# A change to a kernel

A Trainium2 kernel in raw Bass. Each change is traced through the code before it is run; then its result is given, and at the end why.

## The inputs

The reference program's inputs, by name, type and shape:

~~~text
x: float32 [10000, 768]
src: int32 [20000]
dst: int32 [20000]
L0_gnn_W0: float32 [768, 768]
L0_gnn_al0: float32 [12, 64]
L0_gnn_ar0: float32 [12, 64]
L0_gnn_b0: float32 [768]
L0_gnn_W1: float32 [768, 768]
L0_gnn_al1: float32 [12, 64]
L0_gnn_ar1: float32 [12, 64]
L0_gnn_b1: float32 [768]
L0_gnn_W2: float32 [768, 768]
L0_gnn_al2: float32 [1, 768]
L0_gnn_ar2: float32 [1, 768]
L0_gnn_b2: float32 [768]
L1_gnn_W1: float32 [1024, 768]
L1_gnn_att_src1: float32 [8, 128]
L1_gnn_att_dst1: float32 [8, 128]
L1_gnn_b1: float32 [1024]
L1_gnn_W2: float32 [768, 1024]
L1_gnn_att_src2: float32 [1, 768]
L1_gnn_att_dst2: float32 [1, 768]
L1_gnn_b2: float32 [768]
~~~

## The kernel

This version passes the check below. Parts that the changes do not touch are left out, as marked.

~~~python
from contextlib import ExitStack
import concourse.bass as bass
from concourse import mybir
ALU = mybir.AluOpType
ACT = mybir.ActivationFunctionType
F32 = mybir.dt.float32
I32 = mybir.dt.int32
AX = mybir.AxisListType.X
P = 128
NODES = 10000
TILES = (NODES + P - 1) // P
ROWS = TILES * P
EDGES = 20000
EC = (EDGES + P - 1) // P
EPAD = EC * P
D = 768
DW = 1024
# ... lines 18 to 22 left out
RSQRT_BITS = 0x5F3759DF
BUCKETS = 8
RING = 4
# ... lines 26 to 32 stand in the diff
        self.din, self.heads, self.dim = din, heads, dim
        self.out = heads * dim
        self.kc = din // P
        self.groups = 2 if self.out == D else 3
        self.width = -(-(self.out + 2 * heads) // (2 * self.groups)) * 2 * self.groups
        self.cols = self.width // self.groups
        self.eps, self.residual = eps, residual
LAYERS = [Layer(D, 12, 64, 1e-30, True), Layer(D, 12, 64, 1e-30, True), Layer(D, 1, 768, 1e-30, True),
          Layer(D, 8, 128, 1e-16, False), Layer(DW, 1, 768, 1e-16, False)]
AFTER = ["elu", "elu", "norm_x", "relu", "norm_y"]
class Tile:
    def __init__(self, t, par, use):
        self.t, self.par, self.use = t, par, use
# ... lines 46 to 62 left out
            body(Tile(i * 2 + (peel + k), par, i + (peel + k) // 2))
    for t in range(peel + 2 * pairs, TILES):
        body(Tile(t, t % 2, t // 2))
# ... lines 66 to 72 stand in the diff
        def sem(name):
            return ctx.enter_context(nc.semaphore(name))
        z_dram = [nc.dram_tensor(f"z{a}_rows", (ROWS, L.width), F32).ap() for a, L in enumerate(LAYERS)]
        y_dram = nc.dram_tensor("y_rows", (ROWS, D), F32).ap()
        node_tab = nc.dram_tensor("node_tab", (ROWS, ROW), I32).ap()
        place_tab = nc.dram_tensor("place_tab", (ROWS, ROW), I32).ap()
        w_sb = [sb(f"w{a}", [P, L.kc, L.width]) for a, L in enumerate(LAYERS)]
        near = sb("near", [P, 2, 4, ZMAX])
        acc = sb("acc", [P, 2, DW])
        expo = sb("expo", [P, DW])
# ... lines 83 to 89 stand in the diff
        ones = sb("ones", [P, P])
        dst_i = sb("dst_i", [P, 3, EC], I32)
        src_i = sb("src_i", [P, 3, EC], I32)
# ... lines 93 to 100 left out
        rank_i = sb("rank_i", [P, 2, TILES], I32)
        stage = sb("stage", [P, RING, ROW + 1], I32)
        idx_tab = sb("idx_tab", [P, TILES, 4], I32)
# ... lines 104 to 110 stand in the diff
        gslot = sb("gslot", [P, 2])
        gfar = sb("gfar", [P, 2])
# ... lines 113 to 116 left out
        relus = expo
# ... lines 118 to 124 left out
        w_s = sb("w_s", [P, 4, 12])
# ... lines 126 to 129 left out
        xw_s = sb("xw_s", [P, 4, 12])
        xslot = sb("xslot", [P, 2])
# ... lines 132 to 140 left out
        most = scans[:, 0:2, :].rearrange("p q c -> p (q c)")
# ... lines 142 to 146 left out
        etmp = acc[:, 1, 0:EC]
        wprod = acc[:, 0, :]
        zps = ctx.enter_context(nc.psum_tensor("zps", [P, 2, 3, 512], F32))
        tps = ctx.enter_context(nc.psum_tensor("tps", [P, 1024], F32))
        edges_in = sem("edges_in")
        consts_in = sem("consts_in")
        rows_in = sem("rows_in")
        w_in = [sem(f"w_in{a}") for a in range(5)]
        x_in = [sem(f"x_in{i}") for i in range(2)]
        z0_out = [sem(f"z0_out{i}") for i in range(2)]
        bias_in = sem("bias_in")
        fchain = sem("fchain")
        slot_chain = sem("slot_chain")
        nchain = sem("nchain")
# ... lines 161 to 168 left out
        achain = sem("achain")
# ... lines 170 to 184 left out
        tables_ready = sem("tables_ready")
        waits_met = sem("waits_met")
        cleared = sem("cleared")
        gathered = [sem(f"gathered{i}") for i in range(2)]
        rows_used = sem("rows_used")
        dif_ready = sem("dif_ready")
# ... lines 191 to 197 stand in the diff
        acc_ready = sem("acc_ready")
        elu_ready = sem("elu_ready")
        rstd_ready = sem("rstd_ready")
        h_ready = sem("h_ready")
        normed_ready = sem("normed_ready")
        turned = sem("turned")
        hT_ready = sem("hT_ready")
# ... lines 205 to 207 left out
        y_out = [sem(f"y_out{i}") for i in range(2)]
        block = ctx.enter_context(nc.Block())
        def alone(eng):
            eng.sem_inc(waits_met, 1)
# ... lines 212 to 216 left out
        def _(sp):
            for k in range(3):
                sp.dma_start(dst_i[:, k, :], dst_ext[k:k + EPAD].rearrange("(p c) -> p c", c=EC)).then_inc(edges_in, 16)
                sp.dma_start(src_i[:, k, :], src_ext[k:k + EPAD].rearrange("(p c) -> p c", c=EC)).then_inc(edges_in, 16)
            sp.dma_start(edge_i[:], edge_no).then_inc(edges_in, 16)
            sp.dma_start(ident[:], ident_in).then_inc(consts_in, 16)
            sp.dma_start(before[:], before_in).then_inc(consts_in, 16)
            sp.dma_start(node_tab, node_rows).then_inc(rows_in, 16)
            def load_weights(a):
                L = LAYERS[a]
# ... lines 227 to 239 stand in the diff
                             zout[:, T.par, 0:LAYERS[0].width]).then_inc(z0_out[T.par], 16)
            def move(T):
                if not (isinstance(T.t, int) and T.t < 2):
                    sp.wait_ge(mm_done, T.t - 1)
                sp.dma_start(hT[:, T.par, 0:D], x_tiles[bass.ds(T.t, 1)].rearrange("t p n -> (t p) n")).then_inc(x_in[T.par], 16)
                if not (isinstance(T.t, int) and T.t < 2):
                    store_z0(T.back(2))
# ... lines 247 to 255 stand in the diff
                L = LAYERS[a]
                for g in range(L.groups):
                    for c in range(L.kc):
                        mm = pe.matmul(zps[:, T.par, g, 0:L.cols], hT[:, T.par, c * P:(c + 1) * P],
# ... lines 260 to 262 left out
            def first_layer(T):
                pe.wait_ge(x_in[T.par], (T.use + 1) * 16)
# ... lines 265 to 267 left out
            pe.wait_ge(consts_in, 32)
# ... lines 269 to 286 left out
            pe.matmul(tps[:, 512:512 + BUCKETS], ones[:], counts[:, 0, :], start=True, stop=True).then_inc(counts_summed, 1)
# ... lines 288 to 291 left out
            pe.transpose(tps[0:TILES, 0:P], len_tab[:, :, 0], ident[:]).then_inc(lens_turned, 1)
            pe.wait_ge(most_ready, 1)
            pe.transpose(tps[0:1, 512:512 + TILES], most[0:TILES, 0:1], ident[0:TILES, 0:TILES]).then_inc(most_turned, 1)
            pe.wait_ge(tables_ready, 1)
            for a in range(1, 5):
                L = LAYERS[a]
                base = (a - 1) * TILES
# ... lines 299 to 305 stand in the diff
                def multiply(T):
                    pe.wait_ge(hT_ready, T.t + base + 1)
# ... lines 308 to 316 left out
        def _(act):
            def take_z(a, T):
                L = LAYERS[a]
                act.wait_ge(mm_done, T.t + a * TILES + 1)
                act.activation(zout[:, T.par, 0:L.width].rearrange("p (g n) -> p g n", g=L.groups),
                               zps[:, T.par, 0:L.groups, 0:L.cols], ACT.Copy).then_inc(z_ready, 1)
            def first_layer(T):
                if not (isinstance(T.t, int) and T.t < 2):
                    act.wait_ge(z0_out[T.par], T.use * 16)
                take_z(0, T)
            tile_loop(act, first_layer, 3)
            act.wait_ge(tables_ready, 1)
            for a in range(5):
                L = LAYERS[a]
                norm = AFTER[a].startswith("norm")
                base = a * TILES
                further = act.value_load(sched[0:1, FURTHER:FURTHER + 1], min_val=0, max_val=TILES)
                total = act.value_load(sched[0:1, STEPS + TILES:STEPS + TILES + 1], min_val=0, max_val=EDGES)
                step_base = total * a
                def weigh(T):
                    act.wait_ge(dif_ready, T.t + base + 1)
                    act.activation(p_s[:, T.par, :, 0:L.heads], dif[:, T.par, :, 0:L.heads], ACT.Exp).then_inc(exp_ready, 1)
                def weigh_extra(T):
                    with act.If(further > T.t):
                        n = act.value_load(sched[0:1, bass.ds(T.t, 1)], min_val=1, max_val=EDGES)
                        done = act.value_load(sched[0:1, bass.ds(T.t + STEPS, 1)], min_val=0, max_val=EDGES)
                        with act.Fori(0, n) as j:
# ... lines 344 to 358 stand in the diff
                        for k in range(3):
                            steps = [lambda: act.activation(y2, y, ACT.Square),
                                     lambda: act.activation(vy2, y2, ACT.Copy, scale=v),
                                     lambda: act.activation(c, vy2, ACT.Identity, scale=-0.5, bias=slots[:, 4:5]),
                                     lambda: act.activation(y, c, ACT.Copy, scale=y)]
                            for m, make in enumerate(steps):
                                if k == 2 and m == 3:
                                    make().then_inc(rstd_ready, 1)
                                else:
                                    make().then_inc(achain, 1)
                                    act.wait_ge(achain, at + (4 * k + m + 1))
                def take_h(T):
# ... lines 371 to 381 stand in the diff
                    take_z(a + 1, T)
# ... lines 383 to 390 stand in the diff
                        finish(T)
                    if a < 4:
                        if not (isinstance(T.t, int) and T.t < late):
# ... lines 394 to 405 left out
        def _(pool):
# ... lines 407 to 428 left out
            pool.wait_ge(tables_ready, 1)
            def rows_of(table, target, index, signal):
                pool.indirect_dma_start(
                    out=target, out_offset=None, in_=table,
                    in_offset=bass.IndirectOffsetOnAxis(ap=index, axis=0),
                    bounds_check=ROWS - 1, oob_is_err=False).then_inc(signal, 16)
# ... lines 435 to 438 left out
            for a in range(5):
                L = LAYERS[a]
                norm = AFTER[a].startswith("norm")
                base = a * TILES
                norms = TILES * (1 if a == 4 else 0)
                for i in range(2):
                    if a == 0:
                        pool.wait_ge(z0_out[i], 16 * USES[i])
                    else:
                        pool.wait_ge(z_out[i], 16 * USES[i] * a)
# ... lines 449 to 454 stand in the diff
                def fetch(T):
                    if isinstance(T.t, int) and T.t < 2:
                        if a:
                            pool.wait_ge(rows_used, base)
                    else:
                        pool.wait_ge(rows_used, T.t + base - 1)
                        alone(pool)
                    pool.tensor_copy(gidx[:, T.par, :], idx_tab[:, bass.ds(T.t, 1), :].rearrange("p t k -> p (t k)")).then_inc(gcopied, 1)
                    pool.tensor_copy(glen[:], len_tab[:, bass.ds(T.t, 1), :].rearrange("p t k -> p (t k)")).then_inc(gcopied, 1)
                    pool.tensor_copy(gslot[:], slots[:, 2:4]).then_inc(gcopied, 1)
                    pool.wait_ge(gcopied, (T.t + base + 1) * 3)
                    alone(pool)
                    for k in range(2):
                        rows_of(z_dram[a], near[:, T.par, k, 0:L.width], gidx[:, T.par, k:k + 1], gathered[T.par])
# ... lines 469 to 476 stand in the diff
                        done = pool.value_load(sched[0:1, bass.ds(T.t + STEPS, 1)], min_val=0, max_val=EDGES)
                        with pool.Fori(0, n) as j:
                            g = step_base + done + j
                            pool.tensor_scalar(gfar[:], gslot[:], glen[:, 0:1], float(FAR), ALU.is_ge, ALU.mult).then_inc(gchain, 1)
# ... lines 481 to 491 left out
                            for k in range(2):
                                pool.indirect_dma_start(
                                    out=gsrc[:, k:k + 1], out_offset=None, in_=src_ext.rearrange("(n o) -> n o", o=1),
                                    in_offset=bass.IndirectOffsetOnAxis(ap=gedge[:, k:k + 1], axis=0),
                                    bounds_check=EDGES - 1, oob_is_err=False).then_inc(src_in, 16)
                            pool.wait_ge(src_in, g * 32 + 32)
                            alone(pool)
                            pool.wait_ge(extra_used, free_base + done + j + T.t + 1)
# ... lines 500 to 504 left out
                def spread_z(T):
                    pool.wait_ge(z_ready, T.t + base + TILES + 1)
                    alone(pool)
                    pool.tensor_copy(sidx[:, T.par, :], idx_tab[:, bass.ds(T.t, 1), 0:1].rearrange("p t k -> p (t k)")).then_inc(scopied, 1)
                    pool.wait_ge(scopied, T.t + base + 1)
                    alone(pool)
                    to_rows(z_dram[a + 1], zout[:, T.par, 0:LAYERS[a + 1].width], sidx[:, T.par, :], z_out[T.par])
                def spread_y(T):
                    pool.wait_ge(normed_ready, T.t + norms + 1)
                    alone(pool)
                    pool.tensor_copy(yidx[:, T.par, :], idx_tab[:, bass.ds(T.t, 1), 0:1].rearrange("p t k -> p (t k)")).then_inc(ycopied, 1)
                    pool.wait_ge(ycopied, T.t + norms + 1)
# ... lines 517 to 533 left out
            for i in range(2):
                pool.wait_ge(y_out[i], 16 * 2 * USES[i])
        @block.vector
        def _(dve):
            chained = [0]
            def link(ins):
                ins.then_inc(chain, 1)
                chained[0] += 1
                dve.wait_ge(chain, chained[0])
            link(dve.memset(acc[:], 0.0))
            link(dve.memset(one_row[:], 1.0))
            link(dve.memset(ones[:], 1.0))
            link(dve.memset(carried[:], 0.0))
# ... lines 547 to 552 stand in the diff
                    link(dve.memset(w_sb[a][:, :, used:L.width], 0.0))
            dve.wait_ge(edges_in, 16 * 7)
# ... lines 555 to 589 left out
            def wlink(ins, at):
                ins.then_inc(wchain, 1)
# ... lines 592 to 604 left out
            dve.sem_inc(w_ready, 1)
            def stage_rows(source, ncols, before_cols):
                def column(c, j, turn):
                    if not (isinstance(turn, int) and turn == 0):
                        dve.wait_ge(ring_out[j], turn * 16)
                    dve.tensor_copy(stage[:, j, :], source[:, bass.ds(c, 1), :].rearrange("p t k -> p (t k)")).then_inc(staged, 1)
# ... lines 611 to 644 left out
            link(dve.scalar_tensor_tensor(nrow[:, :, ROW], rank_i[:, 0, :], float(TILES), rank_i[:, 1, :], ALU.mult, ALU.add))
            stage_rows(nrow, TILES, EC)
# ... lines 647 to 652 stand in the diff
                link(dve.tensor_scalar(rank_f[:], nload[:, :, LEN], float(k), float(FAR), ALU.is_le, ALU.mult))
                link(dve.tensor_tensor(idx_tab[:, :, 1 + k], rank_f[:], nload[:, :, SRC + k], ALU.add))
                link(dve.tensor_scalar(mask_tab[:, :, 1 + k], nload[:, :, LEN], float(k), NONE, ALU.is_le, ALU.mult))
# ... lines 656 to 658 left out
            dve.wait_ge(lens_turned, 1)
            dve.tensor_reduce(most[0:TILES, 0:1], tps[0:TILES, 0:P], AX, ALU.max).then_inc(most_ready, 1)
# ... lines 661 to 667 stand in the diff
            link(dve.tensor_copy(sched[0:1, 0:TILES], most[0:1, 0:TILES]))
            link(dve.tensor_scalar(sched[0:1, 0:TILES], sched[0:1, 0:TILES], 1, None, ALU.logical_shift_right))
# ... lines 670 to 681 stand in the diff
            for a in range(5):
                L = LAYERS[a]
# ... lines 684 to 700 stand in the diff
                    product = near[:, T.par, 1, 0:L.out]
                    return [lambda: dve.tensor_tensor(heads_of(product, L), heads_of(rows, L), over_dim(weight, L), ALU.mult),
                            lambda: dve.tensor_tensor(target, target, product, ALU.add)]
# ... lines 704 to 710 stand in the diff
                    def link(ins):
                        ins.then_inc(signal, 1)
                        here[0] += 1
                        dve.wait_ge(signal, start + here[0])
                    return link
# ... lines 716 to 725 stand in the diff
                    link(dve.tensor_tensor(e, rows[:, :, L.out:L.out + H], times(own_er(T), 4), ALU.add))
                    link(dve.scalar_tensor_tensor(e, e, SLOPE, e, ALU.mult, ALU.max))
                    link(dve.tensor_tensor(e, e, mask_tab[:, bass.ds(T.t, 1), :].rearrange("p t k -> p (t k)").unsqueeze(2).to_broadcast([P, 4, H]), ALU.add))
# ... lines 729 to 732 left out
                def sums(T, link):
                    total_ = total_of(T)
                    rows = near[:, T.par]
                    dve.wait_ge(exp_ready, T.t + base + 1)
                    p4 = p_s[:, T.par, :, 0:H]
                    link(dve.scalar_tensor_tensor(half[:, :, 0:H], p4[:, 0:2, :], L.eps / 2, p4[:, 2:4, :], ALU.add, ALU.add))
                    link(dve.tensor_tensor(den[:, 0, 0:H], half[:, 0, 0:H], half[:, 1, 0:H], ALU.add))
                    link(dve.reciprocal(rden[:, 0:H], den[:, 0, 0:H]))
# ... lines 741 to 789 stand in the diff
                    total_, rows = total_of(T), near[:, T.par, 2:4]
                    link = linker(xchain, total * sum(X_LINKS[:a]) + (done + j) * X_LINKS[a], here)
                    dve.wait_ge(extra_in, (step_base + done + j) * 32 + 32)
                    e = xe_s[:, :, 0:H]
                    m0, m1 = m_s[:, T.par, 0:H], xm_s[:, 0:H]
                    link(dve.tensor_scalar(xmask[:], xslot[:], len_tab[:, bass.ds(T.t, 1), 0:1].rearrange("p t k -> p (t k)"), NONE, ALU.is_ge, ALU.mult))
                    link(dve.tensor_scalar(xslot[:], xslot[:], 2.0, None, ALU.add))
                    link(dve.tensor_tensor(e, rows[:, :, L.out:L.out + H], times(own_er(T), 2), ALU.add))
                    link(dve.scalar_tensor_tensor(e, e, SLOPE, e, ALU.mult, ALU.max))
                    link(dve.tensor_tensor(e, e, xmask[:].unsqueeze(2).to_broadcast([P, 2, H]), ALU.add))
                    link(dve.tensor_tensor(m1, xe_s[:, 0, 0:H], m0, ALU.max))
                    link(dve.tensor_tensor(m1, xe_s[:, 1, 0:H], m1, ALU.max))
                    link(dve.tensor_tensor(xdif[:, 0:2, 0:H], e, times(m1, 2), ALU.subtract))
                    dve.tensor_tensor(xdif[:, 2, 0:H], m0, m1, ALU.subtract).then_inc(xdif_ready, 1)
                    dve.wait_ge(xexp_ready, step_base + done + j + 1)
                    link(dve.tensor_copy(m0, m1))
                    link(dve.tensor_tensor(den[:, 1, 0:H], den[:, 0, 0:H], xp_s[:, 2, 0:H], ALU.mult))
                    link(dve.tensor_tensor(rden[:, 0:H], xp_s[:, 0, 0:H], xp_s[:, 1, 0:H], ALU.add))
                    link(dve.tensor_tensor(den[:, 0, 0:H], den[:, 1, 0:H], rden[:, 0:H], ALU.add))
                    link(dve.reciprocal(rden[:, 0:H], den[:, 0, 0:H]))
                    link(dve.tensor_tensor(xw_s[:, 2, 0:H], den[:, 1, 0:H], rden[:, 0:H], ALU.mult))
                    link(dve.tensor_tensor(xw_s[:, 0:2, 0:H], xp_s[:, 0:2, 0:H], times(rden[:, 0:H], 2), ALU.mult))
                    if H == 1:
                        link(dve.tensor_scalar(total_, total_, xw_s[:, 2, 0:1], None, ALU.mult))
                    else:
                        link(dve.tensor_tensor(heads_of(total_, L), heads_of(total_, L), over_dim(xw_s[:, 2, 0:H], L), ALU.mult))
                    for k in range(2):
                        for make in weighted(T, total_, rows[:, k, 0:L.out], xw_s[:, k, 0:H]):
                            link(make())
                    if L.residual or H == 1:
                        link(dve.tensor_scalar(xw_s[:, 3, 0:H], xw_s[:, 2, 0:H], -1.0, 1.0, ALU.mult, ALU.add))
                    if L.residual:
# ... lines 822 to 828 stand in the diff
                def settle(T, link):
# ... lines 830 to 841 stand in the diff
                        alone(dve)
                        mv, guess = mean_var[:, T.par, :], rstd[:, T.par, 0:1]
                        link(dve.bn_aggr(mv, stats[:].rearrange("p g s -> p (g s)")))
# ... lines 845 to 862 stand in the diff
                            dve.wait_ge(turned, T.t + base - 1)
                            if not (isinstance(T.t, int) and T.t < 2):
                                dve.wait_ge(y_out[T.par], T.use * 16)
                        else:
                            dve.wait_ge(y_out[T.par], (T.use + USES[T.par]) * 16)
                        dve.tensor_scalar(h[:, T.par, 0:D], v, mean_var[:, T.par, 0:1], rstd[:, T.par, 0:1].bitcast(F32), ALU.subtract, ALU.mult).then_inc(normed_ready, 1)
                        dve.wait_ge(normed_ready, norms + 1)
                        if a == 2:
                            dve.sem_inc(h_ready, 1)
                def tile(T):
                    here = [0]
                    link = linker(chain, T.t * per_tile[0] + links_before, here)
                    sums(T, link)
# ... lines 876 to 890 stand in the diff
def ring_uses(cols, j):
    return cols // RING + (1 if j < cols % RING else 0)
_WEIGHTS = ["L0_gnn_W0", "L0_gnn_W1", "L0_gnn_W2", "L1_gnn_W1", "L1_gnn_W2"]
_LEFTS = ["L0_gnn_al0", "L0_gnn_al1", "L0_gnn_al2", "L1_gnn_att_src1", "L1_gnn_att_src2"]
_RIGHTS = ["L0_gnn_ar0", "L0_gnn_ar1", "L0_gnn_ar2", "L1_gnn_att_dst1", "L1_gnn_att_dst2"]
_BIASES = ["L0_gnn_b0", "L0_gnn_b1", "L0_gnn_b2", "L1_gnn_b1", "L1_gnn_b2"]
def kernel(**inputs):
# ... lines 898 to 900 left out
    arrays, aps = {}, {}
    nc = bacc.Bacc("TRN2", target_bir_lowering=False, num_devices=1)
    def give(name, a):
        a = np.ascontiguousarray(a)
        arrays["in_" + name] = a
        aps[name] = nc.dram_tensor("in_" + name, a.shape, mybir.dt.from_np(a.dtype), kind="ExternalInput").ap()
# ... lines 907 to 912 left out
    give("dst_ext", np.concatenate([np.full(1, -1, dst.dtype), dst, far]))
    give("src_ext", np.concatenate([src, np.zeros(EPAD - EDGES + 2, src.dtype)]))
    give("edge_no", np.arange(EPAD, dtype=np.int32).reshape(P, EC))
# ... lines 916 to 921 stand in the diff
        w = np.asarray(inputs[name])
        give(name, w.T if name.startswith("L1") else w)
    for name in _LEFTS + _RIGHTS + _BIASES:
        give(name, np.asarray(inputs[name]).reshape(1, -1))
# ... lines 926 to 931 stand in the diff
~~~

## The check

Each version is built for the chip and then run in the instruction-level simulator with its race detector on. The run must end, and the outputs must be finite and agree with the reference within bounds. A version can fail by a data race, a semaphore race, a deadlock, NaN or inf, wrong values, a read of memory that it has not written, or a refusal by the build. The simulator fills memory that was never written with NaN and refuses most reads of bytes that still belong to an earlier tile. The race detector takes semaphore waits and drains, with what follows from them, as order. Queue order serves between TensorE's matmuls and transposes, except in the row-tile case below; on another engine it does not order a compute instruction's write after an earlier compute instruction's read, whatever the distance. It also counts as data races, when nothing orders them, two engines on one PSUM bank and 32-partition quadrant, reads included; two matmuls from different row tiles of one tiling mode into one bank and quadrant; and two Pool instructions in which different Q7 cores both read or both write the same 16 partitions, the cores being counted from each operand's start partition. A wait on an engine's compute instruction covers its earlier compute instructions. Most reads of SBUF or PSUM bytes last written under another tensor's name are refused, padding included.

## Change 1, to the kernel above

~~~diff
--- before.py
+++ after.py
@@ -26,7 +26,7 @@
 START, LEN, SELF, NODE, SRC = 0, 1, 2, 3, 4
 ROW = 8
 STEPS = TILES
-FURTHER, SEVERAL, LINKED, SEVERAL_OF = (2 * TILES + k for k in (1, 2, 3, 4))
+FURTHER, TRIPLE, SEVERAL = (2 * TILES + k for k in (1, 2, 3))
 ZMAX = 1044
 class Layer:
     def __init__(self, din, heads, dim, eps, residual):
@@ -66,7 +66,7 @@
 LAST = Tile(TILES - 1, (TILES - 1) % 2, (TILES - 1) // 2)
 USES = [(TILES + 1) // 2, TILES // 2]
 def gat_program(nc, x_tiles, x_rows, dst_ext, src_ext, edge_no, node_rows, ident_in, before_in,
-                weights, lefts, rights, biases, out):
+                weights, lefts, rights, biases, turned_biases, out):
     with ExitStack() as ctx:
         def sb(name, shape, dt=F32):
             return ctx.enter_context(nc.sbuf_tensor(name, shape, dt))
@@ -83,7 +83,8 @@
         h = sb("h", [P, 2, DW])
         hT = sb("hT", [P, 2, DW])
         zout = sb("zout", [P, 2, ZMAX])
-        bias = sb("bias", [P, DW])
+        bias = sb("bias", [P, D])
+        bias_t = sb("bias_t", [P, 3, DW // P])
         resid = sb("resid", [P, 2, D])
         ident = sb("ident", [P, P])
         before = sb("before", [P, P])
@@ -104,7 +105,7 @@
         mask_tab = sb("mask_tab", [P, TILES, 4])
         len_tab = sb("len_tab", [P, TILES, 2])
         sched = sb("sched", [P, 2 * TILES + 6], I32)
-        slots = sb("slots", [P, 5])
+        slots = sb("slots", [P, 6])
         gidx = sb("gidx", [P, 2, 4], I32)
         sidx = sb("sidx", [P, 2, 1], I32)
         yidx = sb("yidx", [P, 2, 1], I32)
@@ -191,7 +192,7 @@
         exp_ready = sem("exp_ready")
         xdif_ready = sem("xdif_ready")
         xexp_ready = sem("xexp_ready")
-        gathered_more = [sem(f"gathered_more{i}") for i in range(2)]
+        elu_biased = sem("elu_biased")
         extra_in = sem("extra_in")
         extra_used = sem("extra_used")
         src_in = sem("src_in")
@@ -227,13 +228,15 @@
                 sp.dma_start(w_sb[a][:, :, 0:L.out], weights[a].rearrange("(c p) n -> p c n", p=P)).then_inc(w_in[a], 16)
                 sp.dma_start(leftright[a][:, 0, 0:L.out], lefts[a].to_broadcast([P, L.out])).then_inc(w_in[a], 16)
                 sp.dma_start(leftright[a][:, 1, 0:L.out], rights[a].to_broadcast([P, L.out])).then_inc(w_in[a], 16)
+            for k, a in enumerate(a for a in range(5) if not AFTER[a].startswith("norm")):
+                sp.dma_start(bias_t[:, k, 0:LAYERS[a].out // P], turned_biases[a]).then_inc(consts_in, 16)
             def load_bias(a):
                 L = LAYERS[a]
-                sp.dma_start(bias[:, 0:L.out], biases[a].to_broadcast([P, L.out])).then_inc(bias_in, 16)
+                sp.dma_start(bias[:], biases[a].to_broadcast([P, L.out])).then_inc(bias_in, 16)
             load_weights(0)
             for a in range(1, 5):
                 load_weights(a)
-            load_bias(0)
+            load_bias(2)
             def store_z0(T):
                 sp.wait_ge(z_ready, T.t + 1)
                 sp.dma_start(z_dram[0].rearrange("(t p) n -> t p n", p=P)[bass.ds(T.t, 1)].rearrange("t p n -> (t p) n"),
@@ -247,9 +250,8 @@
             tile_loop(sp, move, 3)
             store_z0(LAST.back(1))
             store_z0(LAST)
-            for a in range(1, 5):
-                sp.wait_ge(rows_used, TILES * a)
-                load_bias(a)
+            sp.wait_ge(rows_used, TILES * 3)
+            load_bias(4)
         @block.tensor
         def _(pe):
             def products(a, T):
@@ -299,7 +301,7 @@
                 def turn_h(T):
                     pe.wait_ge(h_ready, T.t + base + 1)
                     if not (isinstance(T.t, int) and T.t + base == 0):
-                        pe.wait_ge(hT_ready, T.t + base)
+                        pe.wait_ge(elu_biased if AFTER[a - 1] == "elu" else hT_ready, T.t + base)
                     for c in range(L.kc):
                         turn = pe.transpose(tps[:, c * P:(c + 1) * P], h[:, T.par, c * P:(c + 1) * P], ident[:])
                     turn.then_inc(turned, 1)
@@ -344,15 +346,9 @@
                             act.wait_ge(xdif_ready, step_base + done + j + 1)
                             act.activation(xp_s[:, :, 0:L.heads], xdif[:, :, 0:L.heads], ACT.Exp).then_inc(xexp_ready, 1)
                 def finish(T):
-                    if AFTER[a] == "elu":
-                        elus = (a * TILES + T.t)
-                        act.wait_ge(acc_ready, elus + 1)
-                        act.activation(relus[:, 0:D], acc[:, 0, 0:D], ACT.Relu, scale=-1.0).then_inc(achain, 1)
-                        act.wait_ge(achain, elus + 1)
-                        act.activation(expo[:, 0:D], relus[:, 0:D], ACT.Exp, scale=-1.0).then_inc(elu_ready, 1)
                     if AFTER[a].startswith("norm"):
                         norms = (TILES * (1 if a == 4 else 0)) + T.t
-                        act.wait_ge(acc_ready, 2 * TILES + norms + 1)
+                        act.wait_ge(acc_ready, norms + 1)
                         v = mean_var[:, T.par, 1:2]
                         y, y2, vy2, c = (rstd[:, T.par, k:k + 1].bitcast(F32) for k in range(4))
                         at = norms * 11 + 2 * TILES
@@ -371,11 +367,22 @@
                     M = LAYERS[a + 1]
                     act.wait_ge(turned, T.t + base + 1)
                     act.wait_ge(mm_done, T.t + (a + 1) * TILES - 1)
-                    if AFTER[a] == "relu":
-                        act.activation(hT[:, T.par, 0:M.din], tps[:, 0:M.din], ACT.Relu).then_inc(hT_ready, 1)
+                    if norm:
+                        act.activation(hT[:, T.par, 0:M.din], tps[:, 0:M.din], ACT.Copy).then_inc(hT_ready, 1)
                     else:
-                        act.activation(hT[:, T.par, 0:M.din], tps[:, 0:M.din], ACT.Copy,
-                                       bias=-1.0 if AFTER[a] == "elu" else 0.0).then_inc(hT_ready, 1)
+                        func, k = (ACT.Relu, 2) if AFTER[a] == "relu" else (ACT.Identity, a)
+                        for c in range(M.kc):
+                            s = slice(c * P, (c + 1) * P)
+                            ins = act.activation(hT[:, T.par, s], tps[:, s], func, bias=bias_t[:, k, c:c + 1])
+                        ins.then_inc(hT_ready if AFTER[a] == "relu" else elu_biased, 1)
+                    if AFTER[a] == "elu":
+                        elus = T.t + base
+                        act.wait_ge(elu_biased, elus + 1)
+                        if not (isinstance(T.t, int) and elus == 0):
+                            act.wait_ge(hT_ready, elus)
+                        act.activation(relus[:, 0:D], hT[:, T.par, 0:D], ACT.Relu, scale=-1.0, bias=slots[:, 5:6]).then_inc(achain, 1)
+                        act.wait_ge(achain, elus + 1)
+                        act.activation(expo[:, 0:D], relus[:, 0:D], ACT.Exp, scale=-1.0).then_inc(elu_ready, 1)
                 def free_and_take_z(T, first_two):
                     if not first_two:
                         act.wait_ge(z_out[T.par], (USES[T.par] * a + T.use) * 16)
@@ -383,8 +390,6 @@
                 late = 1 if norm else 0
                 def step(T):
                     weigh_extra(T)
-                    if not norm:
-                        finish(T)
                     if not (isinstance(T.t, int) and T.t == TILES - 1):
                         weigh(T.ahead())
                     if norm:
@@ -449,6 +454,7 @@
                     if a == 4:
                         pool.wait_ge(y_out[i], 16 * USES[i])
                 further = pool.value_load(sched[0:1, FURTHER:FURTHER + 1], min_val=0, max_val=TILES)
+                triple = pool.value_load(sched[0:1, TRIPLE:TRIPLE + 1], min_val=0, max_val=TILES)
                 several = pool.value_load(sched[0:1, SEVERAL:SEVERAL + 1], min_val=0, max_val=TILES)
                 total = pool.value_load(sched[0:1, STEPS + TILES:STEPS + TILES + 1], min_val=0, max_val=EDGES)
                 step_base, free_base = total * a, (total + further) * a
@@ -469,8 +475,13 @@
                     if norm:
                         rows_of(x_rows if a == 2 else y_dram, resid[:, T.par, :], gidx[:, T.par, 0:1], gathered[T.par])
                     with pool.If(several > T.t):
-                        for k in (2, 3):
-                            rows_of(z_dram[a], near[:, T.par, k, 0:L.width], gidx[:, T.par, k:k + 1], gathered_more[T.par])
+                        rows_of(z_dram[a], near[:, T.par, 2, 0:L.width], gidx[:, T.par, 2:3], gathered[T.par])
+                        with pool.If(triple > T.t):
+                            rows_of(z_dram[a], near[:, T.par, 3, 0:L.width], gidx[:, T.par, 3:4], gathered[T.par])
+                        with pool.Else():
+                            pool.sem_inc(gathered[T.par], 16)
+                    with pool.Else():
+                        pool.sem_inc(gathered[T.par], 32)
                 def fetch_further(T):
                     with pool.If(further > T.t):
                         n = pool.value_load(sched[0:1, bass.ds(T.t, 1)], min_val=1, max_val=EDGES)
@@ -547,6 +558,7 @@
             for k in range(4):
                 link(dve.memset(slots[:, k:k + 1], float(k + 1)))
             link(dve.memset(slots[:, 4:5], 1.5))
+            link(dve.memset(slots[:, 5:6], -1.0))
             for a, L in enumerate(LAYERS):
                 used = L.out + 2 * L.heads
                 if used < L.width:
@@ -647,6 +659,8 @@
             for a in range(1, 5):
                 score_columns(a)
             link(dve.memset(near[:], 0.0))
+            dve.wait_ge(consts_in, 16 * 5)
+            link(dve.tensor_scalar(bias_t[:, 0:2, 0:D // P], bias_t[:, 0:2, 0:D // P], -1.0, None, ALU.add))
             dve.wait_ge(places_in, 16)
             link(dve.tensor_copy(idx_tab[:, :, 0], nload[:, :, NODE]))
             for k in range(3):
@@ -661,7 +675,7 @@
             dve.wait_ge(most_turned, 1)
             link(dve.memset(sched[:], 0))
             link(dve.memset(most[0:1, :], 0.0))
-            for least, place in ((1, LINKED), (2, SEVERAL), (4, FURTHER)):
+            for least, place in ((2, SEVERAL), (3, TRIPLE), (4, FURTHER)):
                 link(dve.tensor_scalar(most[0:1, 0:TILES], tps[0:1, 512:512 + TILES], float(least), None, ALU.is_ge))
                 link(dve.tensor_reduce(most[0:1, place:place + 1], most[0:1, 0:TILES], AX, ALU.add))
             link(dve.tensor_scalar(most[0:1, 0:TILES], tps[0:1, 512:512 + TILES], -2.0, 0.0, ALU.add, ALU.max))
@@ -670,12 +684,7 @@
             link(dve.tensor_copy(most[0:1, 0:TILES], sched[0:1, 0:TILES]))
             link(dve.tensor_tensor_scan(most[0:1, STEPS + 1:STEPS + 1 + TILES], one_row[0:1, 0:TILES], most[0:1, 0:TILES],
                                         0.0, ALU.mult, ALU.add))
-            link(dve.tensor_copy(sched[0:1, STEPS:LINKED + 1], most[0:1, STEPS:LINKED + 1]))
-            link(dve.tensor_scalar(most[0:1, SEVERAL_OF:SEVERAL_OF + 1], most[0:1, SEVERAL:SEVERAL + 1], 1.0, None, ALU.add))
-            link(dve.tensor_copy(most[0:1, SEVERAL_OF + 1:SEVERAL_OF + 2], most[0:1, SEVERAL:SEVERAL + 1]))
-            link(dve.tensor_copy(sched[0:1, SEVERAL_OF:SEVERAL_OF + 2], most[0:1, SEVERAL_OF:SEVERAL_OF + 2]))
-            dve.tensor_scalar(sched[0:1, SEVERAL_OF:SEVERAL_OF + 2], sched[0:1, SEVERAL_OF:SEVERAL_OF + 2], 1, None,
-                              ALU.logical_shift_right).then_inc(tables_ready, 1)
+            dve.tensor_copy(sched[0:1, STEPS:SEVERAL + 1], most[0:1, STEPS:SEVERAL + 1]).then_inc(tables_ready, 1)
             dve.wait_ge(tables_ready, 1)
             rows_before = [0, 0]
             links_before = chained[0]
@@ -684,17 +693,20 @@
                 H = L.heads
                 norm = AFTER[a].startswith("norm")
                 base = a * TILES
-                rows_a = 3 if norm else 2
+                rows_a = 5 if norm else 4
                 further = dve.value_load(sched[0:1, FURTHER:FURTHER + 1], min_val=0, max_val=TILES)
                 several = dve.value_load(sched[0:1, SEVERAL:SEVERAL + 1], min_val=0, max_val=TILES)
-                several_of = [dve.value_load(sched[0:1, SEVERAL_OF + i:SEVERAL_OF + i + 1], min_val=0, max_val=TILES) for i in range(2)]
-                linked = dve.value_load(sched[0:1, LINKED:LINKED + 1], min_val=0, max_val=TILES)
+                triple = dve.value_load(sched[0:1, TRIPLE:TRIPLE + 1], min_val=0, max_val=TILES)
                 total = dve.value_load(sched[0:1, STEPS + TILES:STEPS + TILES + 1], min_val=0, max_val=EDGES)
                 step_base = total * a
                 per_tile = [0]
-                kept = expo
+                kept = expo if norm else acc[:, 0]
                 keeps_before = sum(1 for M in LAYERS[:a] if M.residual)
-                dve.wait_ge(bias_in, 16 * (a + 1))
+                if norm:
+                    dve.wait_ge(bias_in, 16 if a == 2 else 32)
+                if a == 3:
+                    for i in range(2):
+                        dve.wait_ge(y_out[i], 16 * USES[i])
                 def weighted(T, target, rows, weight):
                     if H == 1:
                         return [lambda: dve.scalar_tensor_tensor(target, rows, weight, target, ALU.mult, ALU.add)]
@@ -704,7 +716,7 @@
                 def times(ap, n):
                     return ap.unsqueeze(1).to_broadcast([P, n, H])
                 def total_of(T):
-                    return acc[:, T.par if norm else 0, 0:L.out]
+                    return (acc if norm else h)[:, T.par, 0:L.out]
                 def own_er(T):
                     return near[:, T.par, 0, L.out + H:L.out + 2 * H]
                 def linker(signal, start, here):
@@ -716,10 +728,6 @@
                 def scores(T):
                     here = [0]
                     link = linker(schain, (T.t + base) * 5, here)
-                    alone(dve)
-                    with dve.If(several > T.t):
-                        dve.wait_ge(gathered_more[T.par], (several_of[T.par] * a + T.use) * 32 + 32)
-                        alone(dve)
                     dve.wait_ge(gathered[T.par], (T.use * rows_a + (rows_before[T.par] + rows_a)) * 16)
                     rows = near[:, T.par]
                     e = e_s[:, :, 0:H]
@@ -741,49 +749,51 @@
                     link(dve.tensor_tensor(w_s[:, :, 0:H], p4, times(rden[:, 0:H], 4), ALU.mult))
                     if L.residual:
                         link(dve.tensor_scalar(w_s[:, 0, 0:H], w_s[:, 0, 0:H], 1.0, None, ALU.add))
-                    alone(dve)
-                    if L.residual:
-                        with dve.If(further > T.t):
-                            dve.tensor_copy(kept[:, 0:L.out], rows[:, 0, 0:L.out]).then_inc(fchain, 1)
-                            dve.wait_ge(fchain, further * keeps_before + T.t + 1)
-                            alone(dve)
+                    if not norm and (a > 0 or not (isinstance(T.t, int) and T.t < 2)):
+                        dve.wait_ge(turned, T.t + base - 1)
+                        alone(dve)
                     def weigh_rows(n):
-                        shape = [P, n, H, L.dim]
                         view = rows[:, 0:n, 0:L.out].rearrange("p k (h d) -> p k h d", h=H)
-                        return dve.tensor_tensor(view, view, w_s[:, 0:n, 0:H].unsqueeze(3).to_broadcast(shape), ALU.mult)
-                    nlink = linker(nchain, (T.t + base) * 4, [0])
+                        return dve.tensor_tensor(view, view, w_s[:, 0:n, 0:H].unsqueeze(3).to_broadcast([P, n, H, L.dim]), ALU.mult)
+                    def sum_rows(n):
+                        if H == 1:
+                            todo = [lambda: dve.scalar_tensor_tensor(total_, rows[:, 0, 0:L.out], w_s[:, 0, 0:1], bias[:], ALU.mult, ALU.add)]
+                            todo += [lambda k=k: dve.scalar_tensor_tensor(total_, rows[:, k, 0:L.out], w_s[:, k, 0:1], total_, ALU.mult, ALU.add)
+                                     for k in range(1, n)]
+                        else:
+                            todo = [lambda: weigh_rows(n)]
+                            if n == 4:
+                                todo += [lambda: dve.tensor_tensor(rows[:, 0:2, 0:L.out], rows[:, 0:2, 0:L.out], rows[:, 2:4, 0:L.out], ALU.add)]
+                            todo += [lambda: dve.tensor_tensor(total_, rows[:, 0, 0:L.out], rows[:, 1, 0:L.out], ALU.add)]
+                            if n == 3:
+                                todo += [lambda: dve.tensor_tensor(total_, total_, rows[:, 2, 0:L.out], ALU.add)]
+                        for k, make in enumerate(todo[:-1]):
+                            make().then_inc(nchain, 1)
+                            dve.wait_ge(nchain, (T.t + base) * 4 + (k + 1))
+                        todo[-1]().then_inc(nchain, 5 - len(todo))
                     with dve.If(several > T.t):
-                        if H == 1:
-                            nlink(dve.scalar_tensor_tensor(total_, rows[:, 0, 0:L.out], w_s[:, 0, 0:1], bias[:, 0:L.out], ALU.mult, ALU.add))
-                            for k in range(1, 4):
-                                nlink(dve.scalar_tensor_tensor(total_, rows[:, k, 0:L.out], w_s[:, k, 0:1], total_, ALU.mult, ALU.add))
-                            alone(dve)
-                        else:
-                            nlink(weigh_rows(4))
-                            nlink(dve.tensor_tensor(rows[:, 0:2, 0:L.out], rows[:, 0:2, 0:L.out], rows[:, 2:4, 0:L.out], ALU.add))
-                            nlink(dve.tensor_tensor(total_, rows[:, 0, 0:L.out], rows[:, 1, 0:L.out], ALU.add))
-                            dve.sem_inc(nchain, 1)
+                        with dve.If(triple > T.t):
+                            if L.residual:
+                                with dve.If(further > T.t):
+                                    dve.tensor_copy(kept[:, 0:L.out], rows[:, 0, 0:L.out]).then_inc(fchain, 1)
+                                    dve.wait_ge(fchain, further * keeps_before + T.t + 1)
+                                    alone(dve)
+                            sum_rows(4)
+                            with dve.If(further > T.t):
+                                dve.wait_ge(nchain, (T.t + base) * 4 + 4)
+                                n = dve.value_load(sched[0:1, bass.ds(T.t, 1)], min_val=1, max_val=EDGES)
+                                done = dve.value_load(sched[0:1, bass.ds(T.t + STEPS, 1)], min_val=0, max_val=EDGES)
+                                dve.sem_inc(extra_used, 1)
+                                dve.tensor_copy(xslot[:], slots[:, 2:4]).then_inc(slot_chain, 1)
+                                dve.wait_ge(slot_chain, further * a + T.t + 1)
+                                alone(dve)
+                                with dve.Fori(0, n) as j:
+                                    extra_step(T, done, j)
+                        with dve.Else():
+                            sum_rows(3)
                     with dve.Else():
-                        nlink = linker(nchain, (T.t + base) * 4, [0])
-                        if H == 1:
-                            nlink(dve.scalar_tensor_tensor(total_, rows[:, 0, 0:L.out], w_s[:, 0, 0:1], bias[:, 0:L.out], ALU.mult, ALU.add))
-                            nlink(dve.scalar_tensor_tensor(total_, rows[:, 1, 0:L.out], w_s[:, 1, 0:1], total_, ALU.mult, ALU.add))
-                        else:
-                            nlink(weigh_rows(2))
-                            nlink(dve.tensor_tensor(total_, rows[:, 0, 0:L.out], rows[:, 1, 0:L.out], ALU.add))
-                        dve.sem_inc(nchain, 1)
-                        dve.sem_inc(nchain, 1)
+                        sum_rows(2)
                     dve.wait_ge(nchain, (T.t + base) * 4 + 4)
-                    alone(dve)
-                    with dve.If(further > T.t):
-                        n = dve.value_load(sched[0:1, bass.ds(T.t, 1)], min_val=1, max_val=EDGES)
-                        done = dve.value_load(sched[0:1, bass.ds(T.t + STEPS, 1)], min_val=0, max_val=EDGES)
-                        dve.sem_inc(extra_used, 1)
-                        dve.tensor_copy(xslot[:], slots[:, 2:4]).then_inc(slot_chain, 1)
-                        dve.wait_ge(slot_chain, further * a + T.t + 1)
-                        alone(dve)
-                        with dve.Fori(0, n) as j:
-                            extra_step(T, done, j)
                 X_LINKS = [23, 23, 21, 20, 20]
                 def extra_step(T, done, j):
                     here = [0]
@@ -822,7 +832,7 @@
                         for make in weighted(T, total_, kept[:, 0:L.out], xw_s[:, 3, 0:H]):
                             link(make())
                     if H == 1:
-                        for make in weighted(T, total_, bias[:, 0:L.out], xw_s[:, 3, 0:H]):
+                        for make in weighted(T, total_, bias[:], xw_s[:, 3, 0:H]):
                             link(make())
                     dve.sem_inc(extra_used, 1)
                     assert here[0] == X_LINKS[a], (a, here)
@@ -830,12 +840,6 @@
                     v = total_of(T)
                     if norm:
                         link(dve.tensor_tensor(v, v, resid[:, T.par, :], ALU.add))
-                    if AFTER[a] == "relu":
-                        dve.wait_ge(turned, T.t + base - 1)
-                        dve.tensor_tensor(h[:, T.par, 0:L.out], v, bias[:, 0:L.out], ALU.add).then_inc(h_ready, 1)
-                        dve.wait_ge(h_ready, T.t + base + 1)
-                    elif H > 1:
-                        link(dve.tensor_tensor(v, v, bias[:, 0:L.out], ALU.add))
                     if norm:
                         for g in range(2):
                             link(dve.bn_stats(stats[:, g, :], v[:, g * (D // 2):(g + 1) * (D // 2)]))
@@ -845,18 +849,15 @@
                         link(dve.tensor_scalar(mv[:, 1:2], mv[:, 1:2], LN_EPS, None, ALU.add))
                         link(dve.tensor_scalar(guess, mv[:, 1:2].bitcast(I32), 1, None, ALU.logical_shift_right))
                         dve.tensor_scalar(guess, guess, -1.0, float(RSQRT_BITS), ALU.mult, ALU.add).then_inc(acc_ready, 1)
-                    if AFTER[a] == "elu":
-                        dve.sem_inc(acc_ready, 1)
+                    else:
+                        dve.sem_inc(h_ready, 1)
                     dve.sem_inc(rows_used, 1)
                 def finish(T):
                     v = total_of(T)
                     norms = T.t + TILES * (1 if a == 4 else 0)
                     if AFTER[a] == "elu":
                         dve.wait_ge(elu_ready, T.t + base + 1)
-                        if a > 0 or not (isinstance(T.t, int) and T.t < 2):
-                            dve.wait_ge(turned, T.t + base - 1)
-                        dve.scalar_tensor_tensor(h[:, T.par, 0:D], v, 0.0, expo[:, 0:D], ALU.max, ALU.add).then_inc(h_ready, 1)
-                        dve.wait_ge(h_ready, T.t + base + 1)
+                        dve.scalar_tensor_tensor(hT[:, T.par, 0:D], hT[:, T.par, 0:D], -1.0, expo[:, 0:D], ALU.max, ALU.add).then_inc(hT_ready, 1)
                     if norm:
                         dve.wait_ge(rstd_ready, norms + 1)
                         if a == 2:
@@ -876,15 +877,12 @@
                     settle(T, link)
                     if not (isinstance(T.t, int) and T.t == TILES - 1):
                         scores(T.ahead())
-                    if not norm:
-                        finish(T)
-                    elif not (isinstance(T.t, int) and T.t == 0):
+                    if not (isinstance(T.t, int) and T.t == 0):
                         finish(T.back(1))
                     per_tile[0] = here[0]
                 scores(Tile(0, 0, 0))
                 tile_loop(dve, tile, 4, 1)
-                if norm:
-                    finish(LAST)
+                finish(LAST)
                 links_before += TILES * per_tile[0]
                 for i in range(2):
                     rows_before[i] += rows_a * USES[i]
@@ -916,6 +914,8 @@
     node_rows = np.zeros((ROWS, ROW), np.int32)
     node_rows[:, NODE] = np.arange(ROWS)
     give("node_rows", node_rows)
+    for k, name in enumerate(_BIASES):
+        give(f"turned_bias{k}", np.asarray(inputs[name]).reshape(-1, P).T)
     give("ident", np.eye(P, dtype=np.float32))
     give("before", np.triu(np.ones((P, P), np.float32), 1))
     for name in _WEIGHTS:
@@ -926,6 +926,6 @@
     out = nc.dram_tensor("out_rows", (ROWS, D), F32, kind="ExternalOutput").ap()
     gat_program(nc, aps["x_tiles"], aps["x_rows"], aps["dst_ext"], aps["src_ext"], aps["edge_no"], aps["node_rows"],
                 aps["ident"], aps["before"], [aps[n] for n in _WEIGHTS], [aps[n] for n in _LEFTS],
-                [aps[n] for n in _RIGHTS], [aps[n] for n in _BIASES], out)
+                [aps[n] for n in _RIGHTS], [aps[n] for n in _BIASES], [aps[f"turned_bias{k}"] for k in range(5)], out)
     r = run_bass_kernel_spmd(nc, [arrays], core_ids=[0])
     return r.results[0]["out_rows"][:NODES]
~~~

### Trace

1. The diff in order.
   - The `sched` places become `FURTHER, TRIPLE, SEVERAL`.
   - `bias` shrinks to D columns, `bias_t` `[P,3,8]` is new, and `slots` gains column 5.
   - `gathered_more` goes and `elu_biased` comes.
   - SP adds three `bias_t` loads on `consts_in`; `bias` is loaded only for layers 2 and 4.
   - PE `turn_h` waits on `elu_biased` for elu layers.
   - ACT drops elu from `finish`; `take_h` adds the bias while leaving `tps` and starts the elu on `hT`.
   - Pool gathers row 2 and row 3 separately, with `sem_inc` filling `gathered`.
   - DVE adds -1 to `bias_t[:,0:2]`, rewrites the schedule counts, sums 2, 3 or 4 rows, writes totals into `h`, and finishes elu in `hT`, one tile later.
   - The host gives five `turned_bias` inputs.

2. Space. `bias` loses 256 floats (1024 bytes) per partition; `bias_t` adds 24 floats and `slots` one. The total falls.

3. `sched` places with TILES = 79: FURTHER 159, TRIPLE 160, SEVERAL 161. STEPS+TILES is 158. The copy `sched[0:1, STEPS:SEVERAL + 1]` covers 79..161, so every value loaded is written before `tables_ready`. The width is 164. This closes.

4. Does `bias_t` hold the right values? The host writes `reshape(-1, P).T`, so element [p,c] is bias[c*128+p]. After the transpose, chunk c of `hT` has feature c*128+p on partition p. `enumerate` gives k = 0,1,2 for layers 0,1,3, and ACT uses k = a for elu and 2 for relu. The shapes are [128,6], [128,6] and [128,8]. The placement is right.

5. Is the elu still right? `hT` holds v+b-1. ACT forms Relu(-(v+b-1)-1) = Relu(-(v+b)), then Exp of its negative. DVE forms max(v+b-1,-1) + exp(min(v+b,0)), which is the elu. `slots[:,5:6]` is set to -1.0 through `link` before `tables_ready`. The values agree.

6. `hT` and `expo` reuse. For tile 2 of layer 0, ACT waits `mm_done` >= 2+79-1 = 80, which is tile 0 of layer 1, the last reader of slot 0. It then waits `elu_biased` >= 3 before reading its own output, and `hT_ready` >= 2 before overwriting `relus`, which is `expo`; DVE has then used tile 1's values. DVE writes `hT` only after `elu_ready`. PE's wait on `elu_biased` >= T+base frees `tps` after tile T-1. These close.

7. `hT_ready` has two incrementing engines. DVE makes 158 increments in layers 0 and 1. ACT's first follows `turned` 159, whose transpose waits `hT_ready` >= 158. The counts stay in order.

8. `gathered`. In a non-norm layer each tile gives 2 gathers (32), then 16+16, or 16 plus `sem_inc` 16, or `sem_inc` 32: 64 = 4*16. A norm layer adds `resid`: 80 = 5*16. DVE waits for the full sum each time. The next fetch on that parity follows `rows_used` of tile T-2, so no later increment can fill an earlier wait. This closes.

9. `nchain`. `sum_rows` has lists of 4, 3, 2 (one head) or 3, 3, 2 (several heads), and the last instruction gives 5-len: 1, 2, 3 or 2, 2, 3. Every branch totals 4. The Trainium skill speaks of compute semaphores stepping by 1, and these last ones step by more; a builder refusal is not shown by the printed lines, so this stays a small risk.

10. Stale `near[:, par, 3]` when a tile has only three rows: the memset or earlier gathers leave finite bytes, and `mask_tab` adds NONE, so that weight vanishes. `sum_rows(3)` does not add row 3. Values hold.

11. `h` at a layer boundary. Tile 0 of layer 1 waits `turned` >= 78, while slot 0 was last read by tile 78 of layer 0. DVE's `finish(LAST)` already waited `elu_ready` 79, which follows `turned` 79. Layer 3 waits `y_out` for both parities before reusing `h`. This closes.

12. ACT now waits in `take_h(T)` for DVE's finish of T-1. DVE does this in tile T after `scores(T+1)`, and ACT has already done `weigh_extra(T)` and `weigh(T+1)`. No cycle is seen there; where z is taken stands in left-out lines.

13. `consts_in`. SP issues:
   `sp.dma_start(ident[:], ident_in).then_inc(consts_in, 16)`
   `sp.dma_start(before[:], before_in).then_inc(consts_in, 16)`
   and now also
   `sp.dma_start(bias_t[:, k, 0:LAYERS[a].out // P], turned_biases[a]).then_inc(consts_in, 16)` three times.
   The total rises from 32 to 80. DVE's new wait, `16 * 5`, takes all of it. PE still has `pe.wait_ge(consts_in, 32)`.

14. Does anything hold the three new DMAs back until PE has passed that wait? Between `before` and the loop SP issues `node_tab` and defines a function; the printed lines contain no `sp.wait_ge`. All five can be in flight together. The Trainium skill's DMA page says completion is not FIFO per issuing engine, and that two DMAs in flight sharing one semaphore can fill an earlier count with the later one's increments. So `ident` (16) plus `bias_t` k=0 (16) reaches 32 with `before` not landed; two bias loads alone also reach 32. In the old version 32 was the whole sum, so only `ident` and `before` could meet it. The suspicion stands: different increments can meet PE's wait.

15. Consequence: PE may read `ident` or `before` ahead of their landing, a data race of the same origin. The semaphore fault is structural, met at PE's first wait whatever the timing. Nothing earlier in the run fails. The multi-step increments remain a lesser build risk. The forecast is a failure at `consts_in`, reported as a semaphore race, with a data race on `ident` or `before` the next likeliest report.

Verdict before the run: it fails with a semaphore race (chance of passing: 7 in 100).

### Result

The version failed with a semaphore race.

~~~text
SemaphoreRace: PE (I-137) waits for semaphore $101 consts_in >= 32, which can be met by SP (I-59) (incremented it to 16), SP (I-60) (incremented it to 32) and also by SP (I-63) (incremented it to 64), SP (I-64) (incremented it to 80): on hardware the wait may pass after either.
~~~

## Trying a fix

Step 14 found it: PE (I-137) waits for 32, the sum of I-59 and I-60, while I-63 and I-64, the bias loads reaching 64 and 80, share `consts_in`. A separate semaphore restores the full count and, unlike delaying SP, adds no order.

~~~diff
--- before.py
+++ after.py
@@ -152,4 +152,5 @@
         edges_in = sem("edges_in")
         consts_in = sem("consts_in")
+        turned_in = sem("turned_in")
         rows_in = sem("rows_in")
         w_in = [sem(f"w_in{a}") for a in range(5)]
@@ -230,5 +231,5 @@
                 sp.dma_start(leftright[a][:, 1, 0:L.out], rights[a].to_broadcast([P, L.out])).then_inc(w_in[a], 16)
             for k, a in enumerate(a for a in range(5) if not AFTER[a].startswith("norm")):
-                sp.dma_start(bias_t[:, k, 0:LAYERS[a].out // P], turned_biases[a]).then_inc(consts_in, 16)
+                sp.dma_start(bias_t[:, k, 0:LAYERS[a].out // P], turned_biases[a]).then_inc(turned_in, 16)
             def load_bias(a):
                 L = LAYERS[a]
@@ -660,5 +661,5 @@
                 score_columns(a)
             link(dve.memset(near[:], 0.0))
-            dve.wait_ge(consts_in, 16 * 5)
+            dve.wait_ge(turned_in, 16 * 3)
             link(dve.tensor_scalar(bias_t[:, 0:2, 0:D // P], bias_t[:, 0:2, 0:D // P], -1.0, None, ALU.add))
             dve.wait_ge(places_in, 16)
~~~

`consts_in` again totals 32, all of PE's wait, and `turned_in` totals 48, all of DVE's. ACT reads `bias_t` after `tables_ready`, which follows that DVE wait, so all three loads are covered. The change removed two `gathered_more` semaphores and added one, so one more restores the old number. What remains is a fault that the first one hid: the larger steps on `nchain`, or the elu hand-over between ACT and DVE, which touches left-out lines. Chance of passing: 77 in 100.

The patched version stopped with an error in the simulator.

~~~text
RuntimeError: Attempt to update semaphore #148 gathered1 but it's being used by a software dma
~~~

### A second try, on top of the first

The first fault is gone; the run now shows another that it hid. The message names semaphore #148, `gathered1`: an update of it was refused because a software DMA uses it. Every gather of `rows_of` is issued by Pool and increments `gathered[T.par]` on completion. The change added `pool.sem_inc(gathered[T.par], 16)` and `pool.sem_inc(gathered[T.par], 32)` to fill a short tile's count up to 64 or 80. Step 8's arithmetic holds, but the means does not: a count owned by these DMAs may not also be raised by an engine. A repair can supply 16 or 32 through the DMAs themselves. In these branches every index of the missing row is `FAR`, so a gather over 16 partitions moves nothing and still completes. Separate semaphores would need further per-parity counts in `sched`.

~~~diff
--- before.py
+++ after.py
@@ -481,7 +481,8 @@
                             rows_of(z_dram[a], near[:, T.par, 3, 0:L.width], gidx[:, T.par, 3:4], gathered[T.par])
                         with pool.Else():
-                            pool.sem_inc(gathered[T.par], 16)
+                            rows_of(z_dram[a], near[0:16, T.par, 3, 0:L.width], gidx[0:16, T.par, 3:4], gathered[T.par])
                     with pool.Else():
-                        pool.sem_inc(gathered[T.par], 32)
+                        for k in (2, 3):
+                            rows_of(z_dram[a], near[0:16, T.par, k, 0:L.width], gidx[0:16, T.par, k:k + 1], gathered[T.par])
                 def fetch_further(T):
                     with pool.If(further > T.t):
~~~

Only Pool's gathers now raise `gathered`, still by 64 or 80 a tile, so DVE's waits are unchanged. The short gathers follow the same `rows_used` wait and precede the same DVE wait as the full ones, so they add no unordered write. The new risk is an indirect gather over 16 partitions, where the printed ones take 128. A later fault in the elu hand-over or in `nchain` may also still be hidden. Chance of passing: 77 in 100.

The patched version passed the check.

The run bears out both causes; no chip ran the patched version. The patch cures the refusal but gives up part of the change: a tile for which `several > T.t` holds and `triple > T.t` fails again issues a gather for row 3, now over 16 partitions. A tile for which `several > T.t` fails issues two such gathers, where the kernel before the change issued neither. Neither place that the first try named, `nchain` and the elu hand-over, held the hidden fault. `rows_of` increments the `signal` passed to it; the printed calls of the changed version pass `gathered[T.par]`. Nor is a missing row's index `FAR` itself: `rank_f[:], nload[:, :, SRC + k], ALU.add` adds a source to it. That such an index lies beyond `ROWS - 1`, so that the gather moves nothing, rests on the value of `FAR`, which stands in left-out lines.

## Why change 1 failed

The rule for `consts_in` is on the Trainium skill's DMA page: completion is not FIFO per issuing engine, and two DMAs in flight on one semaphore can fill an earlier count. Before the change 32 was the whole sum, which protected PE's wait. After it, PE on a chip could read stale constants; no chip run shows it.

The second rule comes from the simulator's refusal: while a software DMA uses a semaphore, an engine's `sem_inc` may not update it, even where the totals agree. Before the change, the printed lines raised `gathered` by gathers alone, and rows 2 and 3 had their own `gathered_more`.

The trace in hindsight. The forecast was right about the first failure. Steps 13 and 14 decided it; step 14 even gives the message's case, "two bias loads alone also reach 32". Step 8 proved false in its close: its totals of 64 and 80 hold, but it took `sem_inc` on `gathered` for a permitted way to reach them, and the second run refused that. Step 9's doubt about the builder is settled for the check: the patched version still contains `todo[-1]().then_inc(nchain, 5 - len(todo))` and passed. The patch leaves the elu algebra of step 5 and the three-row sum of step 10 alone, and changes the `bias_t` loads of step 4 only in their semaphore. Step 12 rested partly on left-out lines; the passing run met no deadlock there. The early read of `ident` or `before` named in step 15 has the same origin as the semaphore race and is not reported in the patched version.

To carry over. When DMA loads are added to a semaphore that already has a waiter, compare every existing wait with the new sum of increments; a wait below that sum can be met by the wrong loads, unless the added ones are ordered after the wait or after the loads that it counts. When a count is padded, check also who may raise it: an engine's `sem_inc` is refused on a semaphore that a software DMA is using.
